# A change to a kernel

A Trainium2 kernel in raw Bass for eight cores. Each change is traced through the code before it is run; then its result is given, and at the end why.

## The inputs

From the reference program:

~~~python
kernel_name = 'mk_seq_postln_d1_jaxref_1024_c2f0b5'
def setup_inputs(seed: int = 0):
    np.random.seed(seed)
    _w = jnp.asarray
    def _L0_attn_setup():
        import jax, jax.numpy as jnp
        import numpy as np
        import math
        D = 1024
        key = jax.random.key(seed)
        ks = jax.random.split(key, 5)
        B, S = (4, 2048)
        scale = 1.0 / math.sqrt(D)
        x = jax.random.normal(ks[0], (B, S, D), dtype=jnp.float32)
        W_qkv = jax.random.normal(ks[1], (D, 3 * D), dtype=jnp.float32) * scale
        b_qkv = jax.random.normal(ks[2], (3 * D,), dtype=jnp.float32) * 0.01
        W_out = jax.random.normal(ks[3], (D, D), dtype=jnp.float32) * scale
        b_out = jax.random.normal(ks[4], (D,), dtype=jnp.float32) * 0.01
        return {'x': x, 'W_qkv': W_qkv, 'b_qkv': b_qkv, 'W_out': W_out, 'b_out': b_out}
    _L0_attn_in = _L0_attn_setup()
    def _L0_ffn_setup():
        import jax, jax.numpy as jnp
        import numpy as np
        DM, NE, ES, ESZ = (1024, 16, 4, 64)
        BATCH, SEQ = (8, 2048)
        key = jax.random.key(seed)
        k = jax.random.split(key, 5)
        scale = 0.02
        return {'x': jax.random.normal(k[0], (BATCH, SEQ, DM), dtype=jnp.float32), 'controller': jax.random.normal(k[1], (DM, NE, ES), dtype=jnp.float32) * scale, 'f1': jax.random.normal(k[2], (DM, NE, ES, ESZ), dtype=jnp.float32) * scale, 'f2': jax.random.normal(k[3], (NE, ES, ESZ, DM), dtype=jnp.float32) * scale, 'bias': jax.random.normal(k[4], (NE, ES, ESZ), dtype=jnp.float32) * scale}
    _L0_ffn_in = _L0_ffn_setup()
    _d = {
        "L0_attn_x": _L0_attn_in["x"],
        "L0_attn_W_qkv": _L0_attn_in["W_qkv"],
        "L0_attn_b_qkv": _L0_attn_in["b_qkv"],
        "L0_attn_W_out": _L0_attn_in["W_out"],
        "L0_attn_b_out": _L0_attn_in["b_out"],
        "L0_ffn_controller": _L0_ffn_in["controller"],
        "L0_ffn_f1": _L0_ffn_in["f1"],
        "L0_ffn_f2": _L0_ffn_in["f2"],
        "L0_ffn_bias": _L0_ffn_in["bias"],
    }
    _x0 = _d["L0_attn_x"]
    _d["L0_attn_x"] = jax.random.normal(jax.random.fold_in(jax.random.key(seed), 1), (8, 4096, 1024), dtype=_x0.dtype)
    del _x0
    return _d
~~~

## The kernel

This version passes the check below.

~~~python
import numpy as np
import ml_dtypes
from contextlib import ExitStack
import concourse.bass as bass
import concourse.mybir as mybir
from concourse.bass_utils import run_bass_kernel_spmd
F32 = mybir.dt.float32
BF16 = mybir.dt.bfloat16
AF = mybir.ActivationFunctionType
ALU = mybir.AluOpType
AX = mybir.AxisListType
S = 4096
D = 1024
NC = 8
ES = 64
FW = 64
G = S // 16
NT = S // 128
NH = 2 * NT
SCALE = 1.0 / 32.0
class Line:
    def __init__(self, sem):
        self.sem = sem
        self.n = 0
        self.ops = []
        self.passed = {}
    def wait(self, *tokens):
        for t in tokens:
            if t is not None and t[1] > self.passed.get(t[0], 0):
                self.passed[t[0]] = t[1]
                self.ops.append(("wait", t[0], t[1]))
    def do(self, fn):
        self.ops.append(("do", fn, None))
    def mark(self, fn):
        self.n += 1
        self.ops.append(("mark", fn, self.sem))
        return (self.sem, self.n)
def build_nc():
    nc = bass.Bass("TRN2", target_bir_lowering=False)
    def din(name, shape, dt=F32):
        return nc.dram_tensor(name, shape, dt, kind="ExternalInput").ap()
    x_d = din("x", [S, D])
    xt_d = din("xt", [D, S])
    wqt_d = din("wqt", [D, D])
    wkt_d = din("wkt", [D, D])
    wvt_d = din("wvt", [D, D])
    wo_d = din("wo", [D, D])
    bcol_d = din("bcol", [128, 24])
    bout_d = din("bout_t", [128, D])
    ctrl_d = din("ctrl", [128, NC * 128])
    f1_d = din("f1", [32 * 128, 1024])
    f2_d = din("f2", [ES * FW, D])
    fbias_d = din("fbias_t", [128, 32])
    tie_d = din("tie", [128, 136])
    glmask_d = din("glmask", [128, 8])
    ident_d = din("ident", [128, 128], BF16)
    y_d = nc.dram_tensor("y", [S, D], F32, kind="ExternalOutput").ap()
    hsp_d = nc.dram_tensor("hsp", [S, D], BF16, kind="Internal").ap()
    f1b_d = nc.dram_tensor("f1b", [32 * 128, 1024], BF16, kind="Internal").ap()
    f2b_d = nc.dram_tensor("f2b", [ES * FW, D], BF16, kind="Internal").ap()
    stack = ExitStack()
    def sb(name, shape, dt):
        return stack.enter_context(nc.sbuf_tensor(name, shape, dt))
    A = sb("arenaA", [128, 32768], BF16)
    B = sb("xT", [128, 32768], BF16)
    V = sb("vw", [128, 32768], BF16)
    WC = sb("wcrow", [128, 1024], F32)
    PC = sb("permC", [128, S], BF16)
    CB = sb("ctrlb", [128, NC * 128], BF16)
    IDT = sb("identb", [128, 128], BF16)
    FBT = sb("fbias", [128, 32], F32)
    GLM = sb("glm", [128, 8], F32)
    BC = sb("bcols", [128, 24], F32)
    BCB = sb("bcolsb", [128, 24], BF16)
    UB = sb("ubias", [128, 8], F32)
    SM = sb("small", [128, 64], F32)
    BN = sb("bnbuf", [128, 160], F32)
    PS = stack.enter_context(nc.psum_tensor("ps", [128, 4096], F32))
    def bank(i):
        return PS[:, i * 512:(i + 1) * 512]
    WV, WO, W2, AM = 0, 8192, 16384, 24576
    QP, P, PT, XR, HB, HT, RT = 0, 4096, 6144, 10240, 16384, 18432, 20480
    XRF = A[:, XR:XR + 6144].bitcast(F32)
    LGF = A[:, RT:RT + 544].bitcast(F32)
    LG = LGF[:, 0:128]
    TIE = LGF[:, 128:256]
    PEN = LGF[:, 256:264]
    GMX = LGF[:, 264:272]
    SCR = A[:, RT + 544:RT + 1568]
    PTM = A[:, 22528:24576]
    WQ, WK, STG = 0, 8192, 16384
    STF = V[:, STG:STG + 16384].bitcast(F32)
    CO = PC[:, 0:2048].bitcast(F32)
    BO = PC[:, 2048:4096].bitcast(F32)
    EPS = SM[:, 0:1]
    T, VE, C, GP, SP = Line("sT"), Line("sV"), Line("sC"), Line("sG"), Line("sS")
    chans = {}
    def dma(q, chan, dst, src, **kw):
        chans[chan] = chans.get(chan, 0) + 16
        q.ops.append(("dma", lambda e, d=dst, s=src, k=kw: e.dma_start(d, s, **k), chan))
        return (chan, chans[chan])
    def mm(out, lhsT, rhs, first, last, mark=False, **kw):
        fn = lambda e, o=out, l=lhsT, r=rhs, a=first, z=last, k=kw: e.matmul(o, l, r, start=a, stop=z, **k)
        if mark:
            return T.mark(fn)
        T.do(fn)
    def tpose(out, src, ident):
        return T.mark(lambda e, o=out, s=src, i=ident: e.transpose(o, s, i))
    def act(out, src, func, **kw):
        return C.mark(lambda e, o=out, s=src, f=func, k=kw: e.activation(o, s, f, **k))
    def ve(method, *a, **kw):
        return VE.mark(lambda e, m=method, a=a, k=kw: m(e, *a, **k))
    copy = lambda e, *a, **k: e.tensor_copy(*a, **k)
    tt = lambda e, *a, **k: e.tensor_tensor(*a, **k)
    ts = lambda e, *a, **k: e.tensor_scalar(*a, **k)
    stt = lambda e, *a, **k: e.scalar_tensor_tensor(*a, **k)
    rmax = lambda e, *a, **k: e.reduce_max(*a, **k)
    recip = lambda e, *a, **k: e.reciprocal(*a, **k)
    bns = lambda e, *a, **k: e.bn_stats(*a, **k)
    bna = lambda e, *a, **k: e.bn_aggr(*a, **k)
    mset = lambda e, *a, **k: e.memset(*a, **k)
    d_bc = dma(C, "bc", BC[:], bcol_d)
    t_eps = ve(mset, EPS, 1e-5)
    C.wait(t_eps)
    act(SM[:, 1:2], EPS, AF.Identity)
    VE.wait(d_bc)
    t_bcb = ve(copy, BCB[:], BC[:])
    def rows(src, d, col, width, dst):
        return (src[d * 128:(d + 1) * 128, col:col + width], dst)
    def halves(src, k, half, at, arena):
        return (src[k * 256:(k + 1) * 256, half * 512:half * 512 + 512].rearrange("(t p) c -> p t c", p=128),
                arena[:, at + k * 2048:at + (k + 1) * 2048].rearrange("p (t c) -> p t c", t=2)[:, :, half * 512:half * 512 + 512])
    feeds = []
    for right, left, r_at, l_at, arena in ((wkt_d, wqt_d, WK, WQ, V), (wo_d, wvt_d, WO, WV, A)):
        for k in range(4):
            for d in (2 * k, 2 * k + 1):
                feeds.append(rows(right, d, 0, 1024, arena[:, r_at + d * 1024:r_at + (d + 1) * 1024]))
            feeds.append(halves(left, k, 0, l_at, arena))
        for k in range(4):
            feeds.append(halves(left, k, 1, l_at, arena))
    for b in range(4):
        for c in range(NC):
            feeds.append(rows(xt_d, c, b * 1024, 1024, B[:, c * S + b * 1024:c * S + (b + 1) * 1024]))
    fed = [None] * len(feeds)
    def feed(j):
        src, dst = feeds[j]
        slot = STF[:, (j % 8) * 1024:(j % 8 + 1) * 1024]
        if len(dst.shape) == 3:
            slot = slot.rearrange("p (t c) -> p t c", t=2)
        if j >= 8:
            SP.wait(fed[j - 8])
        landed = dma(SP, "st%d" % (j % 8), slot, src)
        if j % 2 == 0:
            VE.wait(landed)
            fed[j] = ve(copy, dst, slot)
        else:
            C.wait(landed)
            fed[j] = act(dst, slot, AF.Identity)
    bank_free = [None] * 8
    def product(dst, left, right, first_feed, part):
        for d in range(NC):
            T.wait(fed[first_feed + d // 2 * 3 + d % 2], fed[first_feed + (12 + d // 2 if part else d // 2 * 3 + 2)])
            for r in range(4):
                for h in range(2):
                    bk = r * 2 + h
                    if d == 0:
                        T.wait(bank_free[bk])
                    row = part * 4 + r
                    done = mm(bank(bk), left(d)[:, row * 128:(row + 1) * 128],
                              right(d)[:, h * 512:(h + 1) * 512], d == 0, d == NC - 1, mark=True)
                    if d == NC - 1:
                        out = A[:, dst + row * 1024 + h * 512:dst + row * 1024 + (h + 1) * 512]
                        yield bk, done, out
    def evacuate(triples):
        toks = []
        for n, (bk, done, out) in enumerate(triples):
            if n % 2 == 0:
                VE.wait(done)
                bank_free[bk] = ve(copy, out, bank(bk))
            else:
                C.wait(done)
                bank_free[bk] = act(out, bank(bk), AF.Identity)
            toks.append(bank_free[bk])
        return toks
    wk = lambda d: V[:, WK + d * 1024:WK + (d + 1) * 1024]
    wq = lambda d: V[:, WQ + d * 1024:WQ + (d + 1) * 1024]
    wv = lambda d: A[:, WV + d * 1024:WV + (d + 1) * 1024]
    wo = lambda d: A[:, WO + d * 1024:WO + (d + 1) * 1024]
    def feed_to(n):
        while fed_n[0] < n:
            feed(fed_n[0])
            fed_n[0] += 1
    fed_n = [0]
    feed_to(15)
    am_done = evacuate(list(product(AM, wq, wk, 0, 0)))
    feed_to(23)
    am_done += evacuate(list(product(AM, wq, wk, 0, 1)))
    feed_to(27)
    T.wait(t_bcb, bank_free[0], bank_free[1], bank_free[2])
    for m in range(NC):
        for d in range(NC):
            t_u = mm(bank(0)[:, m:m + 1], wk(d)[:, m * 128:(m + 1) * 128], BCB[:, d:d + 1],
                     d == 0, d == NC - 1, mark=(d == NC - 1))
    for h in range(2):
        for d in range(NC):
            t_wc = mm(bank(1 + h), BCB[:, 8 + d:9 + d].broadcast_to([128, 128]),
                      wq(d)[:, h * 512:(h + 1) * 512], d == 0, d == NC - 1, mark=(d == NC - 1))
    VE.wait(t_u)
    t_ub = ve(copy, UB[:], bank(0)[:, 0:8])
    VE.wait(t_wc)
    t_wcs = ve(copy, WC[:], PS[:, 512:3 * 512])
    bank_free[0], bank_free[1], bank_free[2] = t_ub, t_wcs, t_wcs
    feed_to(35)
    GP.wait(fed[30])
    d_bo = dma(GP, "bo", BO, bout_d)
    d_cb = dma(GP, "cb", CB[:], ctrl_d)
    d_id = dma(GP, "id", IDT[:], ident_d)
    d_fb = dma(GP, "fb", FBT[:], fbias_d)
    d_gl = dma(GP, "gl", GLM[:], glmask_d)
    w2_done = evacuate(list(product(W2, wv, wo, 16, 0)))
    feed_to(42)
    w2_done += evacuate(list(product(W2, wv, wo, 16, 1)))
    T.wait(bank_free[0], bank_free[1])
    for h in range(2):
        for d in range(NC):
            t_co = mm(bank(h), BCB[:, 16 + d:17 + d].broadcast_to([128, 128]),
                      wo(d)[:, h * 512:(h + 1) * 512], d == 0, d == NC - 1, mark=(d == NC - 1))
    VE.wait(t_co, d_bo)
    t_co2 = ve(tt, CO, PS[:, 0:1024], BO, ALU.add)
    bank_free[0], bank_free[1] = t_co2, t_co2
    def values(t, bank_of):
        if t % 8 == 0:
            b = t // 8
            T.wait(*[fed[32 + b * 8 + c] for c in range(NC)])
        if t < 12:
            feed_to(min(42 + 2 * (t + 1), 64))
        if t == 16:
            VE.wait(*fed)
        for h in range(2):
            bk = bank_of(h)
            T.wait(bank_free[bk])
            for c in range(NC):
                done = mm(bank(bk), B[:, c * S + t * 128:c * S + (t + 1) * 128],
                          A[:, W2 + c * 1024 + h * 512:W2 + c * 1024 + (h + 1) * 512],
                          c == 0, c == NC - 1, mark=(c == NC - 1))
            VE.wait(done, t_wc)
            bank_free[bk] = ve(tt, V[:, t * 1024 + h * 512:t * 1024 + (h + 1) * 512],
                               bank(bk), CO[:, h * 512:(h + 1) * 512], ALU.add)
        return bank_free[bk], done
    T.wait(*w2_done)
    for t in range(NT - 2):
        values(t, lambda h: (t * 2 + h) % 8)
    cast_tok = [None, None]
    casts = [0]
    def cast_piece(n):
        if n < 32:
            cast_tok[0] = dma(GP, "fc1", f1b_d[n * 128:(n + 1) * 128, :], f1_d[n * 128:(n + 1) * 128, :])
        else:
            m = n - 32
            cast_tok[1] = dma(GP, "fc2", f2b_d[m * 128:(m + 1) * 128, :], f2_d[m * 128:(m + 1) * 128, :])
    XV = lambda i: XRF[:, (i % 3) * 1024:(i % 3 + 1) * 1024]
    HV = lambda i: A[:, HB + (i % 2) * 1024:HB + (i % 2 + 1) * 1024]
    HTV = lambda i: A[:, HT + (i % 2) * 1024:HT + (i % 2 + 1) * 1024]
    def sm(i, k, n=1):
        o = 4 + (i % 2) * 28 + k
        return SM[:, o:o + n]
    x_land = [None] * NT
    xr_free = [None] * NT
    c_tok = [None] * NT
    mx_tok = {}
    nb_tok = {}
    ex_tok = {}
    pt_tok = {}
    ct_tok = {}
    fac_tok = [None] * NT
    w_tok = [None] * NT
    m1_tok = [None] * NT
    m2_tok = [None] * NT
    agg_tok = [None] * NT
    rs_tok = [None] * NT
    h_tok = [None] * NT
    ht_tok = [None] * NT
    hst_tok = [None] * NT
    lgm_tok = [None] * NT
    lg_tok = [None] * NT
    prm_tok = [None] * NT
    ptr_tok = [None] * NT
    ptm_tok = [None] * NT
    d_tie = [None]
    def load_x(i):
        if i < NT:
            SP.wait(xr_free[i - 3] if i >= 3 else t_co)
            x_land[i] = dma(SP, "xr%d" % (i % 3), XV(i), x_d[i * 128:(i + 1) * 128, :])
    q_done = [None]
    def q_block(b):
        for m in range(NC):
            bk = m % 4
            T.wait(bank_free[bk])
            for c in range(NC):
                done = mm(bank(bk), A[:, AM + c * 1024 + m * 128:AM + c * 1024 + (m + 1) * 128],
                          B[:, c * S + b * 512:c * S + (b + 1) * 512], c == 0, c == NC - 1, mark=(c == NC - 1))
            q_done[0] = done
            C.wait(done)
            bank_free[bk] = act(A[:, QP + m * 512:QP + (m + 1) * 512], bank(bk), AF.Identity, bias=UB[:, m:m + 1])
        return bank_free[3]
    def scores(n):
        i, h = n // 2, n % 2
        for kb in range(4):
            T.wait(bank_free[kb])
            for c in range(NC):
                done = mm(bank(kb), A[:, QP + c * 512 + (i % 4) * 128:QP + c * 512 + (i % 4 + 1) * 128],
                          B[:, c * S + h * 2048 + kb * 512:c * S + h * 2048 + (kb + 1) * 512],
                          c == 0, c == NC - 1, mark=(c == NC - 1))
            mx_tok[n, kb] = done
    def maximum(n, kb):
        VE.wait(mx_tok[n, kb])
        mx_tok[n, kb] = ve(rmax, sm(n // 2, kb), bank(kb), AX.X)
    def row_const(i):
        VE.wait(x_land[i], t_wcs, c_tok[i - 1] if i >= 1 else None)
        c_tok[i] = ve(stt, SCR if i else A[:, PT + 2048:PT + 3072], XV(i), 1.0, WC[:], ALU.mult, ALU.mult, accum_out=sm(i, 5))
    def half_bias(n):
        i, h = n // 2, n % 2
        VE.wait(mx_tok[n, 3], ex_tok.get((n - 1, 1)))
        t = ve(rmax, sm(i, 4), sm(i, 0, 4), AX.X)
        VE.wait(t)
        t = ve(tt, sm(i, 6 + h), sm(i, 4), sm(i, 5), ALU.add)
        VE.wait(t)
        nb_tok[n] = ve(ts, sm(i, 8), sm(i, 6 + h), sm(i, 5), -SCALE, ALU.subtract, ALU.mult)
    def exponent(n):
        i, h = n // 2, n % 2
        C.wait(nb_tok[n])
        for p in range(2):
            C.wait(pt_tok.get((n - 1, p)))
            ex_tok[n, p] = act(A[:, P + p * 1024:P + (p + 1) * 1024], PS[:, p * 1024:(p + 1) * 1024], AF.Exp,
                               bias=sm(i, 8), scale=SCALE, accum_out=sm(i, 10 + 2 * h + p))
            bank_free[2 * p] = bank_free[2 * p + 1] = ex_tok[n, p]
    def turn(n):
        for p in range(2):
            SP.wait(ex_tok[n, p], ct_tok.get(n - 2))
            dst = A[:, PT + (n % 2) * 2048 + p * 1024:PT + (n % 2) * 2048 + (p + 1) * 1024].rearrange(
                "p (c r) -> p c r", c=8)
            pt_tok[n, p] = dma(SP, "pt%d" % ((n % 2) * 2 + p), dst, A[:, P + p * 1024:P + (p + 1) * 1024],
                               transpose=True)
    def context(n):
        i, h = n // 2, n % 2
        if n == 0:
            T.wait(t_co_used)
        for kt in range(16):
            if kt % 8 == 0:
                T.wait(pt_tok[n, kt // 8])
            for v in range(2):
                bk = 4 + 2 * h + v
                if kt == 0:
                    T.wait(bank_free[bk])
                done = mm(bank(bk), A[:, PT + (n % 2) * 2048 + kt * 128:PT + (n % 2) * 2048 + (kt + 1) * 128],
                          V[:, (h * 16 + kt) * 1024 + v * 512:(h * 16 + kt) * 1024 + (v + 1) * 512],
                          kt == 0, kt == 15, mark=(kt == 15))
        ct_tok[n] = done
    def weights_of(i):
        VE.wait(nb_tok[2 * i], nb_tok[2 * i + 1])
        t = ve(tt, sm(i, 14), sm(i, 6), sm(i, 7), ALU.max)
        VE.wait(t)
        t = ve(ts, sm(i, 15), sm(i, 14), -SCALE, None, ALU.mult)
        C.wait(t)
        t = act(sm(i, 16, 2), sm(i, 6, 2), AF.Exp, bias=sm(i, 15), scale=SCALE)
        VE.wait(t, ex_tok[2 * i + 1, 1])
        t = ve(tt, sm(i, 18, 2), sm(i, 10, 4).rearrange("p (h t) -> p h t", t=2)[:, :, 0],
               sm(i, 10, 4).rearrange("p (h t) -> p h t", t=2)[:, :, 1], ALU.add)
        VE.wait(t)
        t = ve(tt, sm(i, 18, 2), sm(i, 18, 2), sm(i, 16, 2), ALU.mult)
        VE.wait(t)
        t = ve(tt, sm(i, 20), sm(i, 18), sm(i, 19), ALU.add)
        VE.wait(t)
        t = ve(recip, sm(i, 21), sm(i, 20))
        VE.wait(t)
        w_tok[i] = ve(ts, sm(i, 22, 2), sm(i, 16, 2), sm(i, 21), None, ALU.mult)
    def merge1(i):
        VE.wait(ct_tok[2 * i], w_tok[i], x_land[i])
        m1_tok[i] = ve(stt, XV(i), PS[:, 4 * 512:6 * 512], sm(i, 22), XV(i), ALU.mult, ALU.add)
        bank_free[4] = bank_free[5] = m1_tok[i]
    def merge2(i):
        VE.wait(ct_tok[2 * i + 1], m1_tok[i])
        m2_tok[i] = ve(stt, XV(i), PS[:, 6 * 512:8 * 512], sm(i, 23), XV(i), ALU.mult, ALU.add)
        bank_free[6] = bank_free[7] = m2_tok[i]
    def stats(i):
        VE.wait(m2_tok[i])
        o = (i % 2) * 16
        ve(bns, BN[:, o:o + 6], XV(i)[:, 0:512])
        t = ve(bns, BN[:, o + 6:o + 12], XV(i)[:, 512:1024])
        VE.wait(t)
        agg_tok[i] = ve(bna, BN[:, o + 12:o + 14], BN[:, o:o + 12])
    def rstd(i):
        o = (i % 2) * 16
        C.wait(agg_tok[i], t_eps)
        t = act(BN[:, o + 14:o + 15], BN[:, o + 13:o + 14], AF.Ln, bias=EPS)
        C.wait(t)
        rs_tok[i] = act(BN[:, o + 14:o + 15], BN[:, o + 14:o + 15], AF.Exp, scale=-0.5)
    def normal(i):
        o = (i % 2) * 16
        VE.wait(rs_tok[i], hst_tok[i - 2] if i >= 2 else None, ht_tok[i - 2] if i >= 2 else None)
        h_tok[i] = ve(ts, HV(i), XV(i), BN[:, o + 12:o + 13], BN[:, o + 14:o + 15], ALU.subtract, ALU.mult)
        xr_free[i] = h_tok[i]
    def store_h(i):
        GP.wait(h_tok[i])
        hst_tok[i] = dma(GP, "h%d" % (i % 2), hsp_d[i * 128:(i + 1) * 128, :], HV(i))
        SP.wait(h_tok[i], lgm_tok[i - 2] if i >= 2 else None)
        ht_tok[i] = dma(SP, "ht%d" % (i % 2), HTV(i).rearrange("p (c r) -> p c r", c=8), HV(i), transpose=True)
    def chosen_bank(i):
        return (3, 3) if i == NT - 1 else (6, 4)
    def logits(i):
        bk = chosen_bank(i)[0]
        T.wait(ht_tok[i], bank_free[bk], d_cb)
        for c in range(NC):
            done = mm(bank(bk)[:, 0:128], CB[:, c * 128:(c + 1) * 128], HTV(i)[:, c * 128:(c + 1) * 128],
                      c == 0, c == NC - 1, mark=(c == NC - 1))
        lgm_tok[i] = done
    def choose(i):
        bk = chosen_bank(i)[0]
        VE.wait(lgm_tok[i], d_tie[0])
        t = ve(tt, LG, bank(bk)[:, 0:128], TIE, ALU.add)
        bank_free[bk] = t
        VE.wait(t)
        l3 = LG.rearrange("p (g t) -> p g t", t=16)
        t = ve(rmax, GMX, l3, AX.X)
        VE.wait(t)
        t = ve(tt, GMX, GMX, PEN, ALU.add)
        VE.wait(t, t_co_used)
        prm_tok[i] = ve(tt, PC[:, i * 128:(i + 1) * 128].rearrange("p (g t) -> p g t", t=16), l3,
                        GMX.unsqueeze(2).broadcast_to([128, 8, 16]), ALU.is_equal)
    def turn_perm(i):
        bk = chosen_bank(i)[1]
        T.wait(prm_tok[i], bank_free[bk], d_id)
        ptr_tok[i] = tpose(bank(bk)[:, 0:64].bitcast(BF16), PC[:, i * 128:(i + 1) * 128], IDT[:])
    def keep_perm(i):
        VE.wait(ptr_tok[i])
        bk = chosen_bank(i)[1]
        v = bank(bk)[:, 0:64].bitcast(BF16).rearrange("p (q g e) -> p q e g", q=2, g=2)
        ptm_tok[i] = ve(rmax, PTM[:, i * 64:(i + 1) * 64].rearrange("p (q e) -> p q e", q=2), v, AX.X)
        bank_free[bk] = ptm_tok[i]
    SEL, INN, PB, F1S = 0, 8192, (24576, 16384), 28672
    INP, YS = (0, 16384), 24576
    YF = A[:, YS:YS + 8192].bitcast(F32)
    ST, MV, RS, SH = 32, 128, 144, 152
    hl_tok = {}
    pb_tok = {}
    g_tok = {}
    sel_tok = {}
    f1_ld = [None] * 32
    f1_tok = {}
    f2_ld = []
    in_tok = {}
    s_tok = {}
    inp_tok = {}
    sw_tok = [None] * 16
    co_tok = [None] * 64
    hr_ld = [None] * 64
    st_tok = [None] * 64
    ag_tok = [None] * NT
    ln2_tok = [None] * 8
    sh_tok = [None] * 8
    po_tok = [None] * 64
    y_dma = [None] * 64
    am_free = [None]
    def load_h(k, lo, hi, half):
        SP.wait(mx_tok[NH - 1, 3], pt_tok[NH - 1, 0], pt_tok[NH - 1, 1], *[hst_tok[t] for t in range(lo, hi)])
        cols = slice(half * 512, half * 512 + 512)
        tok = dma(SP, "hl%d" % (k + 10 * half),
                  B[:, lo * 1024:hi * 1024].rearrange("p (t d) -> p t d", d=1024)[:, :, cols],
                  hsp_d[lo * 128:hi * 128, :].rearrange("(t p) d -> p t d", p=128)[:, :, cols])
        for t in range(lo, hi):
            hl_tok[t, half] = tok
    h_parts = [(g, 4 * g, 4 * g + 4) for g in range(7)] + [(7, 28, 30), (8, 30, 31), (9, 31, 32)]
    def choices(ec, b):
        GP.wait(*[ptm_tok[t] for t in range(b * 8, b * 8 + 8)])
        GP.wait(d_gl, am_free[0])
        if ec == 1:
            GP.wait(hst_tok[NT - 1], hst_tok[NT - 2], ht_tok[NT - 1], ht_tok[NT - 2], lgm_tok[NT - 1])
        if ec >= 2:
            GP.wait(g_tok[(ec - 2) * 8 + 7, 2 * b + 1])
        o = PB[ec % 2] + b * 1024
        dst = A[:, o:o + 1024].rearrange("p (t g e i) -> p t g e i", t=8, g=2, e=16)
        src = PTM[:, b * 512:(b + 1) * 512].rearrange("p (t e) -> p t e", t=8)[:, :, ec * 16:(ec + 1) * 16]
        for g in range(2):
            pb_tok[ec, b] = GP.mark(lambda e, d=dst[:, :, g], s=src, g=g: e.tensor_tensor(
                d, s.unsqueeze(3).broadcast_to([128, 8, 16, 4]),
                GLM[:, g * 4:(g + 1) * 4].unsqueeze(1).unsqueeze(1).broadcast_to([128, 8, 16, 4]), ALU.mult))
    def gather(u, b, q):
        ec, c = u // 8, u % 8
        bk = b % 4 if u >= 3 or b >= 6 else b % 3
        T.wait(bank_free[bk], pb_tok[ec, b // 2])
        for k in range(4):
            t = b * 4 + k
            T.wait(hl_tok[t, c // 4])
            o = PB[ec % 2] + t * 128
            done = mm(bank(bk)[:, k * 128:(k + 1) * 128],
                      B[:, t * 1024 + c * 128:t * 1024 + (c + 1) * 128], A[:, o:o + 128],
                      k == 0, k == 3, mark=(k == 3))
        g_tok[u, b] = done
        src = bank(bk).rearrange("p (t x i) -> p x t i", t=4, i=4)
        o = SEL + (u % 2) * 4096
        dst = A[:, o:o + 4096].rearrange("p (x b t i) -> p x b t i", x=32, b=8, i=4)[:, :, b]
        q.wait(done, f1_tok.get((u - 2, b >= 6)))
        if q is C:
            tok = act(dst, src, AF.Identity)
        else:
            tok = ve(copy, dst, src)
        bank_free[bk] = tok
        sel_tok[u, b] = tok
    def load_f1(u):
        SP.wait(am_free[0], cast_tok[0], f1_tok.get((u - 4, True)))
        o = F1S + (u % 4) * 1024
        f1_ld[u] = dma(SP, "f1%d" % (u % 4), A[:, o:o + 1024], f1b_d[u * 128:(u + 1) * 128, :])
    def product1(u, parts=(0, 1)):
        ec, c = u // 8, u % 8
        lo, hi = (0 if 0 in parts else 96), (128 if 1 in parts else 96)
        T.wait(f1_ld[u], *[sel_tok[u, b] for b in range(lo // 16, hi // 16)])
        o = F1S + (u % 4) * 1024
        sel = A[:, SEL + (u % 2) * 4096:SEL + (u % 2 + 1) * 4096].rearrange("p (g e n) -> p g e n", g=2, e=16)
        for pl in range(8):
            if c == 0 and pl % 2 == 0:
                T.wait(bank_free[4 + pl // 2])
            out = PS[:, 2048 + pl * 256:2048 + (pl + 1) * 256].rearrange("p (g n) -> p g n", g=2)
            for r in range(2):
                pos = 4 * (pl // 2) + 2 * r + pl % 2
                done = mm(out[64 * r:64 * r + 64, :, lo:hi], A[:, o + (pl * 2 + r) * 64:o + (pl * 2 + r + 1) * 64],
                          sel[:, :, pos, lo:hi], c == 0 and pl % 2 == 0 and lo == 0, c == 7 and pl % 2 == 1,
                          mark=(pl == 7 and r == 1))
        for k in parts:
            f1_tok[u, k == 1] = done
    def rectify(ec):
        for pl in range(8):
            pr = ec * 8 + pl
            q = C if (pl // 2) % 2 == 0 else VE
            q.wait(f1_tok[ec * 8 + 7, True], d_fb)
            src = PS[:, 2048 + pl * 256:2048 + (pl + 1) * 256].rearrange("p (g b i) -> p g b i", g=2, b=4)
            dst = A[:, INN + pr * 256:INN + (pr + 1) * 256].rearrange("p (b g i) -> p g b i", g=2, b=4)
            if q is C:
                tok = act(dst, src, AF.Relu, bias=FBT[:, pr:pr + 1])
            else:
                tok = ve(ts, dst, src, FBT[:, pr:pr + 1], 0.0, ALU.add, ALU.max)
            in_tok[pr] = tok
            bank_free[4 + pl // 2] = tok
    def load_f2(k):
        SP.wait(ct_tok[NH - 1], cast_tok[1])
        f2_ld.append(dma(SP, "f2%d" % k, V[:, k * 4096:(k + 1) * 4096].rearrange("p (r d) -> p r d", d=1024),
                         f2b_d[k * 512:(k + 1) * 512, :].rearrange("(r p) d -> p r d", p=128)))
    def made_in(j, k):
        return (k % (4 if j < 3 else 2)) * 2
    def product2(j, k):
        if j > 15:
            return
        b, dq, b0 = j // 4, j % 4, made_in(j, k)
        T.wait(bank_free[b0], bank_free[b0 + 1])
        for m in range(2):
            for h in range(2):
                for r in range(2):
                    pr = h * 16 + 2 * k + m
                    T.wait(f2_ld[pr // 4], in_tok[pr])
                    lo, hi = 64 * r, 64 * r + 64
                    done = mm(PS[64 * h:64 * h + 64, (b0 + r) * 512 + m * 256:(b0 + r) * 512 + (m + 1) * 256],
                              A[lo:hi, INN + pr * 256 + b * 64:INN + pr * 256 + (b + 1) * 64],
                              V[lo:hi, pr * 1024 + dq * 256:pr * 1024 + (dq + 1) * 256],
                              m == 0, m == 1, mark=(m == 1 and h == 1 and r == 1))
        s_tok[j, k] = done
    def product2_out(j, k, q):
        b0 = made_in(j, k)
        src = PS[:, b0 * 512:b0 * 512 + 1024].rearrange("p (e d w) -> p d e w", e=4, w=2)
        o = INP[j % 2]
        dst = A[:, o:o + 8192].rearrange("p (d e w) -> p d e w", e=32, w=2)[:, :, 4 * k:4 * k + 4]
        q.wait(s_tok[j, k], sw_tok[j - 2] if j >= 2 else None, f1_tok[31, True], g_tok[31, 7])
        if q is C:
            tok = act(dst, src, AF.Identity)
        else:
            tok = ve(copy, dst, src)
        bank_free[b0] = bank_free[b0 + 1] = tok
        inp_tok[j, k] = tok
    def swap(j):
        VE.wait(*[inp_tok[j, k] for k in range(8)])
        VE.wait(g_tok[31, 7], co_tok[(j // 2 - 2) * 8 + 7] if j >= 4 else None)
        o, half = INP[j % 2], j // 2 % 2
        src = A[:, o:o + 8192].bitcast(F32).rearrange("p (d g w) -> p d g w", g=16, w=2)
        dst = B[:, half * 16384:(half + 1) * 16384].bitcast(F32).rearrange("p (g d w) -> p d g w", g=16, w=2)
        sw_tok[j] = ve(lambda e, *a: e.transpose(*a), dst[:, (j % 2) * 128:(j % 2 + 1) * 128], src)
    def place(m):
        s, i = m // 8, m % 8
        return s // 2, i, s % 2, s // 2 * 8 + i
    def summed_in(m):
        return m % 4 if 56 <= m < 60 else 4 + m % 4
    def hrv(m):
        if m >= 56:
            return A[:, INP[1] + (m - 56) * 512:INP[1] + (m - 55) * 512]
        return CB[:, (m % 2) * 512:(m % 2 + 1) * 512]
    def load_hr(m):
        b, i, half, t = place(m)
        SP.wait(lgm_tok[NT - 1], sw_tok[15] if m >= 56 else co_tok[m - 2] if m >= 2 else None)
        hr_ld[m] = dma(SP, "hr%d" % (m % 2 if m < 56 else m - 54), hrv(m), hsp_d[t * 128:(t + 1) * 128, half * 512:(half + 1) * 512])
    def combine(m):
        b, i, half, t = place(m)
        bk = summed_in(m)
        T.wait(bank_free[bk], hr_ld[m], sw_tok[m // 8 * 2], sw_tok[m // 8 * 2 + 1])
        mm(bank(bk), IDT[:], hrv(m), True, False)
        vals = B[:, half * 16384:(half + 1) * 16384].rearrange("p (g d k w) -> p g d k w", g=16, k=2, w=2)
        for k in range(4):
            done = mm(bank(bk)[32 * k:32 * k + 32, :], PC[:, t * 128 + k * 32:t * 128 + (k + 1) * 32],
                      vals[:, 2 * i + k // 2, :, k % 2], False, True, mark=(k == 3), tile_position=(0, 32 * k))
        co_tok[m] = done
        if m + 2 < 56:
            load_hr(m + 2)
    def stats2(m):
        b, i, half, t = place(m)
        o = ST + i * 12 + half * 6
        VE.wait(co_tok[m], ag_tok[t - 8] if t >= 8 else None)
        st_tok[m] = ve(bns, BN[:, o:o + 6], bank(summed_in(m)))
        if half:
            VE.wait(st_tok[m], st_tok[m - 8], po_tok[m - 16] if m >= 16 else None, first_tok[m - 16] if m >= 16 else None)
            ag_tok[t] = ve(bna, BN[:, MV + i * 2:MV + i * 2 + 2], BN[:, ST + i * 12:ST + i * 12 + 12])
    def rstd2(g):
        b, q = g // 2, g % 2
        C.wait(*[ag_tok[b * 8 + q * 4 + i] for i in range(4)])
        C.wait(*[po_tok[max((b - 1) * 16 + 8 + q * 4 + i, 0)] for i in range(4)])
        if b:
            C.wait(*[first_tok[(b - 1) * 16 + 8 + q * 4 + i] for i in range(4)])
        rs = BN[:, RS + q * 4:RS + q * 4 + 4]
        var = BN[:, MV:MV + 16].rearrange("p (i w) -> p i w", w=2)[:, q * 4:q * 4 + 4, 1]
        k = act(rs, var, AF.Ln, bias=EPS)
        C.wait(k)
        ln2_tok[g] = act(rs, rs, AF.Exp, scale=-0.5)
    def shift2(g):
        b, q = g // 2, g % 2
        mean = BN[:, MV:MV + 16].rearrange("p (i w) -> p i w", w=2)[:, q * 4:q * 4 + 4, 0]
        VE.wait(ln2_tok[g])
        sh_tok[g] = ve(stt, BN[:, SH + q * 4:SH + q * 4 + 4], mean, -1.0, BN[:, RS + q * 4:RS + q * 4 + 4],
                       ALU.mult, ALU.mult)
    first_tok = [None] * 64
    def finish2(m):
        b, i, half, t = place(m)
        first = YF[:, i * 512:(i + 1) * 512]
        bk = summed_in(m)
        if not half:
            C.wait(st_tok[m], y_dma[m - 16] if m >= 16 else f1_tok[31, True])
            po_tok[m] = act(first, bank(bk), AF.Identity)
        else:
            o = MV + i * 2
            if m >= 56:
                second = A[:, i * 1024:(i + 1) * 1024].bitcast(F32)
                C.wait(sh_tok[t // 4], sw_tok[14])
            else:
                second = WC[:, (m % 2) * 512:(m % 2 + 1) * 512]
                C.wait(sh_tok[t // 4], y_dma[last_second[m % 2]] if last_second[m % 2] else c_tok[NT - 1])
                last_second[m % 2] = m
            po_tok[m] = act(second, bank(bk), AF.Identity, scale=BN[:, RS + i:RS + i + 1], bias=BN[:, SH + i:SH + i + 1])
            SP.wait(po_tok[m])
            y_dma[m] = dma(SP, "yb%d" % (m % 2 if m < 56 else m - 54), y_d[t * 128:(t + 1) * 128, 512:1024], second)
            VE.wait(sh_tok[t // 4], po_tok[m - 8])
            first_tok[m] = ve(ts, first, first, BN[:, o:o + 1], BN[:, RS + i:RS + i + 1], ALU.subtract, ALU.mult)
            GP.wait(first_tok[m])
            y_dma[m - 8] = dma(GP, "ya%d" % i, y_d[t * 128:(t + 1) * 128, 0:512], first)
        bank_free[bk] = po_tok[m]
    last_second = [None, None]
    for i in range(3):
        load_x(i)
    T.wait(t_ub)
    C.wait(t_co, t_ub)
    q_block(0)
    row_const(0)
    T.wait(bank_free[3])
    scores(0)
    for kb in range(4):
        maximum(0, kb)
    half_bias(0)
    exponent(0)
    turn(0)
    for t in (NT - 2, NT - 1):
        t_co_used, v_T = values(t, lambda h: 4 + (t * 2 + h) % 4)
    SP.wait(v_T)
    d_tie[0] = dma(SP, "tie", LGF[:, 128:264], tie_d)
    for n in range(NH + 2):
        e = n + 1
        if e < NH:
            if e % 8 == 0:
                T.wait(q_block(e // 8))
                am_free[0] = q_done[0]
            scores(e)
        first = n >= 1 and n % 2 == 1 and (n - 1) // 2 < NT
        second = n >= 2 and n % 2 == 0 and (n - 2) // 2 < NT
        if first:
            merge1((n - 1) // 2)
        if second:
            merge2((n - 2) // 2)
        if e < NH:
            maximum(e, 0)
        if second:
            stats((n - 2) // 2)
            rstd((n - 2) // 2)
        if e < NH:
            maximum(e, 1)
        if n >= 3 and n % 2 == 1:
            choose((n - 3) // 2)
        if n >= 4 and n % 2 == 0:
            keep_perm((n - 4) // 2)
        if second:
            normal((n - 2) // 2)
            store_h((n - 2) // 2)
            load_x((n - 2) // 2 + 3)
        if e < NH:
            maximum(e, 2)
            maximum(e, 3)
            if e % 2 == 0:
                row_const(e // 2)
            half_bias(e)
            exponent(e)
            if e % 2 == 1:
                weights_of(e // 2)
            turn(e)
        if n < NH:
            GP.wait(ct_tok.get(n - 1))
            while casts[0] < min(64, (n + 1) * 64 // 52):
                cast_piece(casts[0])
                casts[0] += 1
            context(n)
        if n == 58:
            for u in range(4):
                load_f1(u)
            for b in range(3):
                choices(0, b)
        if e == NH - 1:
            for part in h_parts[:9]:
                load_h(*part, 0)
        if n == NH:
            load_h(*h_parts[9], 0)
            for part in h_parts:
                load_h(*part, 1)
            for b in range(6):
                gather(0, b, C)
            product1(0, (0,))
            for b in range(6):
                gather(1, b, C if b % 2 == 0 else VE)
        if n >= 2 and n % 2 == 0 and (n - 2) // 2 < NT:
            logits((n - 2) // 2)
        if n == NH:
            product1(1, (0,))
        if n == NH + 1:
            for b in range(6):
                gather(2, b, C)
        if n >= 3 and n % 2 == 1:
            turn_perm((n - 3) // 2)
    keep_perm(NT - 1)
    product1(2, (0,))
    choices(0, 3)
    for u in range(3):
        gather(u, 6, C)
        gather(u, 7, VE)
        if u > 0:
            product1(u - 1, (1,))
    for u in range(3, 33):
        if u < 32 and u % 8 == 3 and u // 8 < 3:
            for b in range(4):
                choices(u // 8 + 1, b)
        if u < 32:
            for b in range(4):
                gather(u, b, C if b % 2 == 0 else VE)
        product1(u - 1, (1,) if u == 3 else (0, 1))
        if u < 32:
            for b in range(4, 8):
                gather(u, b, C if b % 2 == 0 or (u % 2 == 0 and b == 7) else VE)
        if u + 3 < 32 or u == 3:
            for w in range(4 if u == 3 else u + 3, u + 4):
                load_f1(w)
        if u % 3 == 0 and u // 3 <= 8:
            load_f2(u // 3 - 1)
        if u % 8 == 0:
            rectify(u // 8 - 1)
    load_hr(0)
    load_hr(1)
    product2(0, 0)
    for j in range(17):
        make, new, old = j < 16, j >= 3, j >= 4
        norm = old and (j - 4) % 4 >= 2
        g = (j - 4) // 4 * 2 + (j - 4) % 2
        if norm:
            rstd2(g)
        for k in range(8):
            if make:
                product2(*((j, k + 1) if k < 7 else (j + 1, 0)))
                product2_out(j, k, VE if j < 3 and k % 2 == 0 else C)
            if k == 0 and norm:
                shift2(g)
            if k == 2 and j > 0:
                swap(j - 1)
                if j == 16:
                    for m in range(56, 64):
                        load_hr(m)
            if new and 2 <= k <= 5:
                combine((j - 3) * 4 + k - 2)
            if old and 1 <= k <= 4:
                finish2((j - 4) * 4 + k - 1)
        if new:
            for i in range(4):
                stats2((j - 3) * 4 + i)
    for m in range(56, 60):
        combine(m)
    for m in range(52, 56):
        finish2(m)
    for m in range(60, 64):
        combine(m)
    for m in range(56, 60):
        stats2(m)
    rstd2(6)
    stats2(60)
    stats2(61)
    shift2(6)
    for m in (56, 57):
        finish2(m)
    stats2(62)
    stats2(63)
    rstd2(7)
    for m in (58, 59):
        finish2(m)
    shift2(7)
    for m in range(60, 64):
        finish2(m)
    for c, v in chans.items():
        GP.wait((c, v))
    for q in (T, VE, C):
        GP.wait((q.sem, q.n))
    names = [q.sem for q in (T, VE, C, GP, SP)] + list(chans)
    sems = {s: stack.enter_context(nc.semaphore(s)) for s in names}
    def run(q, e):
        for kind, a, b in q.ops:
            if kind == "wait":
                e.wait_ge(sems[a], b)
            elif kind == "do":
                a(e)
            elif kind == "mark":
                a(e).then_inc(sems[b], 1)
            else:
                a(e).then_inc(sems[b], 16)
    block = stack.enter_context(nc.Block())
    with stack:
        block.tensor(lambda e: run(T, e))
        block.vector(lambda e: run(VE, e))
        block.scalar(lambda e: run(C, e))
        block.gpsimd(lambda e: run(GP, e))
        block.sync(lambda e: run(SP, e))
    return nc
def _lay_out(W_qkv, b_qkv, W_out, b_out, controller, f1, f2, fbias):
    f32 = lambda a: np.asarray(a, np.float32)
    cc = np.ascontiguousarray
    w = f32(W_qkv)
    b = f32(b_qkv)
    half, place = np.meshgrid(np.arange(2), np.arange(32), indexing="ij")
    es_at = ((half * 16 + 2 * (place // 4) + place % 2) * 2 + (place // 2) % 2)
    rows = np.repeat(es_at[:, None, :], 2, axis=1).reshape(128)
    ctrl = f32(controller).reshape(NC, 128, ES)[:, :, rows].transpose(1, 0, 2).reshape(128, NC * 128)
    tie = np.tile(np.linspace(0.0, 1e-6, 16, dtype=np.float32), (128, 8))
    parity = np.arange(128)[:, None] // 32 % 2
    pen = np.where(np.arange(8)[None, :] % 2 == parity, 0.0, 1e30).astype(np.float32)
    tie = np.concatenate([tie, pen], axis=1)
    group = np.array([(j % 4) * 2 + j // 4 for j in range(8)])
    return {
        "wqt": cc(w[:, 0:D].T), "wkt": cc(w[:, D:2 * D].T), "wvt": cc(w[:, 2 * D:3 * D].T),
        "wo": cc(f32(W_out)),
        "bcol": cc(b.reshape(24, 128).T),
        "bout_t": cc(np.tile(f32(b_out), (128, 1))),
        "ctrl": cc(ctrl),
        "f1": cc(f32(f1).reshape(NC, 128, 4, 1024).transpose(2, 0, 1, 3).reshape(32 * 128, 1024)),
        "f2": cc(f32(f2).reshape(ES * FW, D)),
        "fbias_t": cc(f32(fbias).reshape(32, 128).T),
        "tie": cc(tie),
        "glmask": cc((np.arange(128)[:, None] // 16 == group[None, :]).astype(np.float32)),
        "ident": cc(np.eye(128, dtype=ml_dtypes.bfloat16)),
    }
def kernel(L0_attn_x, L0_attn_W_qkv, L0_attn_b_qkv, L0_attn_W_out, L0_attn_b_out,
           L0_ffn_controller, L0_ffn_f1, L0_ffn_f2, L0_ffn_bias):
    x = np.asarray(L0_attn_x, dtype=np.float32)
    shared = _lay_out(L0_attn_W_qkv, L0_attn_b_qkv, L0_attn_W_out, L0_attn_b_out,
                      L0_ffn_controller, L0_ffn_f1, L0_ffn_f2, L0_ffn_bias)
    nc = build_nc()
    in_maps = []
    for b in range(x.shape[0]):
        m = dict(shared)
        m["x"] = np.ascontiguousarray(x[b])
        m["xt"] = np.ascontiguousarray(x[b].T)
        in_maps.append(m)
    res = run_bass_kernel_spmd(nc, in_maps, core_ids=list(range(x.shape[0])))
    return np.stack([np.asarray(r["y"], np.float32) for r in res.results], axis=0)
~~~

## The check

Each version is built for the chip and then run in the instruction-level simulator with its race detector on. The run must end, and the outputs must be finite and agree with the reference within bounds. A version can fail by a data race, a semaphore race, a deadlock, NaN or inf, wrong values, a read of memory that it has not written, or a refusal by the build. The simulator fills memory that was never written with NaN and refuses most reads of bytes that still belong to an earlier tile. The race detector takes semaphore waits and drains, with what follows from them, as order. Queue order serves between TensorE's matmuls and transposes, except in the row-tile case below; on another engine it does not order a compute instruction's write after an earlier compute instruction's read, whatever the distance. It also counts as data races, when nothing orders them, two engines on one PSUM bank and 32-partition quadrant, reads included; two matmuls from different row tiles of one tiling mode into one bank and quadrant; and two Pool instructions in which different Q7 cores both read or both write the same 16 partitions, the cores being counted from each operand's start partition. A wait on an engine's compute instruction covers its earlier compute instructions. Most reads of SBUF or PSUM bytes last written under another tensor's name are refused, padding included.

## Change 1, to the kernel above

~~~diff
--- before.py
+++ after.py
@@ -249,7 +249,7 @@
         return bank_free[bk], done
     T.wait(*w2_done)
     for t in range(NT - 2):
-        values(t, lambda h: (t * 2 + h) % 8)
+        values(t, lambda h: (t * 2 + h + 2) % 8)
     cast_tok = [None, None]
     casts = [0]
     def cast_piece(n):
~~~

### Trace

1. The diff has one hunk. In the loop `for t in range(NT - 2)` (t = 0..29), the bank function of `values` goes from `(t * 2 + h) % 8` to `(t * 2 + h + 2) % 8`. It touches PSUM banks 0..7, their `bank_free` entries, and the waits that TensorE draws from those entries. Shapes, SBUF addresses and channels stay as they are.

2. Bank sequence, h = 0 and 1. t=0: 2,3 (was 0,1). t=1: 4,5. t=2: 6,7. t=3: 0,1. Middle, t=15: 32,33 mod 8 = 0,1. t=27: 0,1. t=28: 2,3. t=29: 60,61 mod 8 = 4,5 (was 2,3). Every bank is in 0..7, and each output is 512 fp32, one full bank.

3. Can a matmul overwrite a bank still being read? `T.wait(bank_free[bk])` precedes each group. At t=0 the entries for banks 2 and 3 come from the second W2 evacuation, bank 2 by VectorE and bank 3 by ScalarE. At t=3 banks 0,1 hold `t_co2`. From t=4 on each entry is the add made four trips before. Bank reuse is closed by that line, and `start` is set on c == 0.

4. What follows the loop? `q_block(0)` takes banks 0..3 and waits on each entry, now the adds of t=27 and t=28. `values(30)` uses `4 + (t * 2 + h) % 4` = 4,5 and waits on the adds of t=29; `values(31)` uses 6,7, last used at t=26. `context(0)` reads V rows up to 31 and waits on `t_co_used`, the add of t=31, which covers the earlier VectorE adds. These places hold.

5. Staging and weights under V: the adds for t=0..15 write over WQ and WK, guarded by `VE.wait(done, t_wc)`; from t=16 on, `VE.wait(*fed)` covers the staging slots. None of this depends on bank numbers.

6. The waits also carried order by transitivity. Which instruction waited for `t_co2` at t=0? `t_co2 = ve(tt, CO, PS[:, 0:1024], BO, ALU.add)` writes CO on VectorE, and `bank_free[0], bank_free[1] = t_co2, t_co2`. Each `values` add reads `CO[:, h * 512:(h + 1) * 512]` on VectorE, with only `VE.wait(done, t_wc)` ahead of it. In the old loop, t=0 made TensorE wait on bank 0, that is on `t_co2`, and `done` handed that order back to VectorE.

7. With the new banks, what TensorE knows before `done` at t=0 is: `w2_done`, `fed[32..39]`, and `bank_free[2]`, `bank_free[3]`. The W2 evacuations precede `t_co2` in VectorE's queue. Feeds 32..41 were issued by `feed_to(35)` and `feed_to(42)`, also before it. `t_wc` is a far older TensorE token. None implies completion of `t_co2`.

8. Could the feeds inside `values(0)` close it? `feed_to(44)` issues feeds 42 and 43. Feed 42 puts `VE.wait(landed)` and a copy between the CO write and the add. Its DMA waited on `fed[34]`, a token before `t_co2`; the SP queue has not waited on any CO token. `fed[42]` is after `t_co2`, but TensorE has no wait that covers it before t=4. So no semaphore path exists.

9. The first TensorE wait on `t_co2` comes at t=3 with bank 0. Thus the adds of t=0, 1 and 2, six reads of CO, follow a VectorE write with only queue order between them.

10. Does queue order serve? The Trainium skill's VectorE page says the pipeline drain does not make a same-engine read-after-write safe without a semaphore. It also says one intervening op removed the stale read in measurement, and feed 42's copy is such an op here; so the chip's values would likely be right. The check, however, counts semaphore waits and drains as order, with queue order granted between TensorE's matmuls and transposes, except in the row-tile case. The copy adds neither a wait on `t_co2` nor an explicit drain.

11. Ranking: there is no bank conflict, no deadlock (all tokens waited on are issued earlier), no unwritten read and no new operand form. The one fault is the unordered write and read of CO at t=0, present on every schedule. The remaining doubt is whether the detector accepts VectorE queue order for a read after a write with an instruction in between. The forecast is a data race on CO between `t_co2` and the first `values` add.

Verdict before the run: it fails with a data race (chance of passing: 18 in 100).

### Result

The version failed with a data race.

~~~text
RaceCondition: Single-core race (core 0)
READ(permC) without proper synchronization with prior op WRITE(permC) which is DVE instruction #42, but this READ is only synchronized with DVE instructions through #41.
Prior Instruction I-9974 : DVE TensorTensor out=[dt.float32@permC_set:[[2048, 128], [1, 1024]]] in=[dt.float32@ps_set:[[4096, 128], [1, 1024]], dt.float32@permC_set+1024:[[2048, 128], [1, 1024]]] op=AluOpType.add  update:S[sV]++1
Current Instruction I-9978 : DVE TensorTensor out=[dt.bfloat16@vw_set:[[32768, 128], [1, 512]]] in=[dt.float32@ps_set+1024:[[4096, 128], [1, 512]], dt.float32@permC_set:[[2048, 128], [1, 512]]] op=AluOpType.add  update:S[sV]++1
~~~

## Trying a fix

Steps 6 to 9 found this fault. DVE #42 is `t_co2`, I-9974, writing CO in permC; #41 is the last W2 evacuation, covered by `w2_done`. I-9978 is the t=0, h=0 add, reading bank 2 at `ps_set+1024`. It needs a wait on `t_co2`.

~~~diff
--- before.py
+++ after.py
@@ -244,5 +244,5 @@
                           A[:, W2 + c * 1024 + h * 512:W2 + c * 1024 + (h + 1) * 512],
                           c == 0, c == NC - 1, mark=(c == NC - 1))
-            VE.wait(done, t_wc)
+            VE.wait(done, t_wc, t_co2)
             bank_free[bk] = ve(tt, V[:, t * 1024 + h * 512:t * 1024 + (h + 1) * 512],
                                bank(bk), CO[:, h * 512:(h + 1) * 512], ALU.add)
~~~

The first add now waits for sV 42, so the CO write is complete before all the `values` reads. `t_co2` is issued earlier and depends on nothing later, so the wait cannot deadlock. `Line.wait` drops the repeats, and no bank, address or increment changes. The rotated banks are each still guarded by `bank_free`, through `q_block(0)` and `values(30)`. A second lost transitive order is the small remaining risk. Chance of passing: 95 in 100.

The patched version passed the check.

The run confirms that the added wait on `t_co2` closes the fault and that no second one was hidden behind it; the patched version was not run on a chip. This is a cure: VectorE waits for the completion of the write whose result it reads. The new bank order stays whole, and the one line also serves `values(30)` and `values(31)`. No other place needs mending.

## Why change 1 failed

The rule comes from the check and the message: VectorE queue order does not order this read after the write; a wait on the write's completion does. Before the change, TensorE's wait on `bank_free[0]` at t=0 was a wait on `t_co2`, and `done` carried that order to VectorE.

Whether a chip is harmed is unclear (not run). The Trainium skill's VectorE page says the drain does not make a same-engine read-after-write safe, but that one intervening op removed the stale read in its measurements. Feed 42's copy intervenes here.

The trace in hindsight. The forecast was right, and steps 6, 7 and 9, which decided it, hold. One detail in step 4 is false: `context(0)` has h = 0 and reads V tiles 0 to 15, while tiles 16 to 31 are first read by `context(1)`. The wait on `t_co_used` comes before both, so the step's conclusion holds. The result settles the doubt left in step 11: the detector does not accept VectorE queue order here, even with feed 42's copy between. The patched version passed with a wait on `t_co2` as its one new line of order, which bears out step 11's ranking of this as the one fault. Neither run settles step 10's remark that chip values would likely be right. That remains an inference from the measured cases.

To carry over. When a change rotates PSUM banks, list what each bank's wait also ordered by transitivity, especially a VectorE result in SBUF that a later VectorE instruction reads. If the bank wait was the only path to that write's completion, the read loses its order although every bank reuse is still guarded.
